# A change to a kernel

A Trainium2 kernel in raw Bass. Each change is traced through the code before it is run; then its result is given, and at the end why.

## The inputs

From the reference program:

~~~python
kernel_name = 'mk_hybrid_d1_jaxref_r8_4eb415'
~~~

The reference program's inputs, by name, type and shape:

~~~text
L0_attn_a_x: float32 [8, 256, 128]
L0_attn_a_gamma: float32 [128]
L0_attn_a_Wq: float32 [128, 1024]
L0_attn_a_Wkv: float32 [128, 128]
L0_attn_a_q_scale: float32 [64]
L0_attn_a_k_scale: float32 [64]
L0_attn_a_null_kv: float32 [2, 2, 64]
L0_attn_a_Wout: float32 [1024, 128]
L0_attn_b_Wq: float32 [128, 128]
L0_attn_b_bq: float32 [128]
L0_attn_b_Wk: float32 [128, 128]
L0_attn_b_bk: float32 [128]
L0_attn_b_Wv: float32 [128, 128]
L0_attn_b_bv: float32 [128]
L0_ffn_gate_w: float32 [8, 128]
L0_ffn_expert_bias: float32 [8]
L0_ffn_w_up: float32 [8, 176, 128]
L0_ffn_w_down: float32 [8, 128, 176]
L0_ffn_shared_w_up: float32 [176, 128]
L0_ffn_shared_w_down: float32 [128, 176]
~~~

## The kernel

This version passes the check below. Parts that the changes do not touch are left out, as marked.

~~~python
from contextlib import ExitStack
import concourse.bass as bass
from concourse import mybir
P = 128
SEQS, SEQ, DIM = 8, 256, 128
TILES = SEQ // P
HEADS, DH = 16, 64
PAIRS = HEADS // 2
NULLS = 2
PREFIX = 64
EXPERTS, HID = 8, 176
REST = HID - P
# ... lines 13 to 17 left out
Q1 = SEQ - KEYS0
# ... lines 19 to 29 left out
SMALL = [("ident", P), ("nullpad", P), ("dsel", PAIRS // 2 * 32), ("ssel", 64), ("bv", P),
# ... lines 31 to 49 left out
    def count(self, per, k):
        if isinstance(self.value, int):
            return max(0, per * self.value + k)
        if (per, k) not in self.held:
            self.held[per, k] = self.eng.snap(self.value * per + k)
        return self.held[per, k]
# ... lines 56 to 64 left out
def hybrid_layer(nc, x_in, small_in, split_in, half_in, wq_in, wout_in, sdn_in, bsel_in, out, phases="AFBG"):
    ctx = ExitStack()
    with ctx:
        def sb(name, shape, dt=F32):
            return ctx.enter_context(nc.sbuf_tensor(name, shape, dt))
        def bank(name, shape=(P, 512), dt=F32):
            return ctx.enter_context(nc.psum_tensor(name, list(shape), dt))
        def sem(name):
            return ctx.enter_context(nc.semaphore(name))
        s_load_x = [sem(f"load_x{i}") for i in range(3)]
        s_attended = sem("attended")
        s_summed = sem("summed")
# ... lines 77 to 81 left out
        s_b_qT = sem("b_qT")
        s_b_qk = sem("b_qk")
        s_b_s = sem("b_s")
        s_b_v = sem("b_v")
        s_b_vb = sem("b_vb")
        s_b_z = sem("b_z")
        s_bn = sem("bn")
        s_bsel_ready = sem("bsel_ready")
        s_denT_psum = sem("denT_psum")
        s_den_chain = sem("den_chain")
        s_den_sb = sem("den_sb")
        s_down = sem("down")
        s_exp0 = sem("exp0")
        s_exp1 = sem("exp1")
        s_gate_chain = sem("gate_chain")
        s_gate_w = sem("gate_w")
        s_half_ready = sem("half_ready")
        s_hq = sem("hq")
        s_kT_psum = sem("kT_psum")
        s_k_hi = sem("k_hi")
        s_k_lo = sem("k_lo")
        s_kn = sem("kn")
        s_krn = sem("krn")
        s_kss = sem("kss")
        s_kv_chain = sem("kv_chain")
        s_kv_psum = sem("kv_psum")
        s_ln_rstd = sem("ln_rstd")
        s_ln_stats = sem("ln_stats")
        s_ln_ve = sem("ln_ve")
        s_load_bsel = sem("load_bsel")
        s_load_half = sem("load_half")
        s_load_sdn = sem("load_sdn")
        s_load_small = sem("load_small")
        s_load_split = sem("load_split")
        s_load_wout = sem("load_wout")
        s_load_wq = sem("load_wq")
        s_logits = sem("logits")
        s_masked0 = sem("masked0")
        s_masked1 = sem("masked1")
        s_masked2 = sem("masked2")
        s_max_chain = sem("max_chain")
        s_nT_hi = sem("nT_hi")
        s_nT_lo = sem("nT_lo")
        s_nT_psum = sem("nT_psum")
        s_neghalf = sem("neghalf")
        s_normed = sem("normed")
        s_o_bc = sem("o_bc")
        s_o_sb = sem("o_sb")
        s_on = sem("on")
        s_prep_dve = sem("prep_dve")
        s_q_bc = sem("q_bc")
        s_q_hi = sem("q_hi")
        s_q_lo = sem("q_lo")
        s_q_psum = sem("q_psum")
        s_q_taken = sem("q_taken")
        s_qk_scale = sem("qk_scale")
        s_qn = sem("qn")
        s_qss = sem("qss")
        s_qssT_psum = sem("qssT_psum")
        s_qss_psum = sem("qss_psum")
        s_rd2 = sem("rd2")
        s_rd2T = sem("rd2T")
        s_rd2T_psum = sem("rd2T_psum")
        s_relu = sem("relu")
        s_rn2 = sem("rn2")
        s_rn2T = sem("rn2T")
        s_rn2T_psum = sem("rn2T_psum")
        s_rsqrt_chain = sem("rsqrt_chain")
        s_rsum_chain = sem("rsum_chain")
        s_s0 = sem("s0")
        s_s1 = sem("s1")
        s_shift = sem("shift")
        s_split_parts = sem("split_parts")
        s_sq_shared = sem("sq_shared")
        s_stored = sem("stored")
        s_tT_hi = sem("tT_hi")
        s_tT_lo = sem("tT_lo")
        s_tT_psum = sem("tT_psum")
        s_tanh = sem("tanh")
        s_up = sem("up")
        s_wq_scaled = sem("wq_scaled")
        s_wq_hi = sem("wq_hi")
        s_wq_lo = sem("wq_lo")
        s_x_done = sem("x_done")
        s_xs = sem("xs")
        s_xsT = sem("xsT")
        s_xsT_psum = sem("xsT_psum")
        s_yT = sem("yT")
        s_yT_psum = sem("yT_psum")
        s_y_psum = sem("y_psum")
        s_zeros = sem("zeros")
        def alone(eng, seq):
            if not isinstance(seq.value, int):
                eng.nop(nofuse=True)
        x_all = sb("x_all", [P, SEQS * TILES, DIM])
        small = sb("small", [P, SMALL_N])
        split_w = sb("split_w", [P, SPLIT_N])
        split_hi = sb("split_hi", [P, SPLIT_N], F32R)
        split_lo = sb("split_lo", [P, SPLIT_N], F32R)
        half_w = sb("half_w", [P, HALF_N])
# ... lines 182 to 184 left out
        wq_lo = sb("wq_lo", [P, HEADS * DH], F32R)
        wout = sb("wout", [P, PAIRS, DIM])
        sdn = sb("sdn", [P, 2, DIM])
        bsel_w = sb("bsel_w", [P, PAIRS, P])
        bsel = sb("bsel", [P, PAIRS, P], F32R)
        neghalf = sb("neghalf", [P, 4])
        warm = sb("warm", [P, 1])
        qk_scale = sb("qk_scale", [P, 1])
        bound = sb("bound", [P, DH])
        bound_max = sb("bound_max", [P, 1])
        shift = sb("shift", [P, 1])
        def field(tile, at, name):
            a, b = at[name]
            return tile[:, a:b]
        def sm(name):
            return field(small, SMALL_AT, name)
        def hi_of(name):
            return field(split_hi, SPLIT_AT, name)
        def lo_of(name):
            return field(split_lo, SPLIT_AT, name)
        def hf(name):
            return field(half, HALF_AT, name)
        ident = sm("ident")
        dsel = sm("dsel").rearrange("p (r m) -> p r m", r=PAIRS // 2)
        ssel = sm("ssel").rearrange("p (u m) -> p u m", u=2)
        stats = sb("stats", [P, TILES, 6])
        mv = sb("mv", [P, 2, TILES, 2])
        ve = sb("ve", [P, 2, TILES])
        rstd = sb("rstd", [P, 2, TILES])
        normed = sb("normed", [P, 2, 2 * TILES, DIM])
        GAP = SEQ + P - NULLS
        nT_hi = sb("nT_hi", [P, NULLS + 2 * GAP], F32R)
        nT_lo = sb("nT_lo", [P, NULLS + 2 * GAP], F32R)
        kv = sb("kv", [P, 2, BLOCKS, 2 * DH])
        ksq = sb("ksq", [P, BLOCKS, DH])
        kss = sb("kss", [P, BLOCKS])
        krn = sb("krn", [P, BLOCKS])
        kn = sb("kn", [P, BLOCKS, 2 * DH])
        k_hi = sb("k_hi", [P, 2, BLOCKS, P], F32R)
        k_lo = sb("k_lo", [P, 2, BLOCKS, P], F32R)
        qsq = sb("qsq", [P, PAIRS, SEQ])
        qf = sb("qf", [P, PAIRS, SEQ])
        q2 = sb("q2", [P, 2, PAIRS, 2, SEQ], F32R)
        qss_sb = sb("qss_sb", [P, SEQ])
        nw = sb("nw", [P, 4, TILES, HEADS])
        rn2 = sb("rn2", [P, TILES, P], F32R)
        rn2T = sb("rn2T", [P, SEQ], F32R)
        p0 = sb("p0", [P, 4, 2, SEQ])
        p1 = sb("p1", [P, 4, 2, Q1])
        p2 = sb("p2", [P, PAIRS, 2, TAIL])
        o_sb = sb("o_sb", [P, 2, PAIRS, SEQ])
        den_sb = sb("den_sb", [P, SEQ])
        rd = sb("rd", [P, TILES, HEADS])
        rd2 = sb("rd2", [P, TILES, P], F32R)
        rd2T = sb("rd2T", [P, SEQ], F32R)
        yT_sb = sb("yT_sb", [P, SEQ])
        tT_hi = sb("tT_hi", [P, 2, SEQ], F32R)
        tT_lo = sb("tT_lo", [P, 2, SEQ], F32R)
        th = sb("th", [P, TILES, EXPERTS])
        score = sb("score", [P, TILES, EXPERTS])
        biased = sb("biased", [P, TILES, EXPERTS])
        top = sb("top", [P, TILES, 8])
        top_at = sb("top_at", [P, TILES, 8], U32)
        chosen = sb("chosen", [P, 2, TILES, EXPERTS])
        gate_w = sb("gate_w", [P, 2, TILES, EXPERTS])
        xs = sb("xs", [P, TILES, EXPERTS, DIM], BF16)
        xsT = sb("xsT", [P, 2, EXPERTS, SEQ], BF16)
        hr = sb("hr", [P, 12, SEQ], BF16)
        o_rows = o_sb[:].rearrange("p a c q -> p (a c q)")
        hq = o_rows[:, 0:12 * SEQ].bitcast(BF16).rearrange("p (a u q) -> p a u q", a=2, u=12)
        sr = sb("sr", [P, 2, SEQ])
        sq2 = o_rows[:, 12 * SEQ:16 * SEQ].rearrange("p (a u q) -> p a u q", a=2, u=2)
        qT = qsq[:, 0:2, :]
        kT = qsq[:, 2:4, :]
        vb = qsq[:, 4:6, :].rearrange("p a (t d) -> p a t d", t=TILES)
        smax = sb("smax", [P, TILES])
        nmax = sb("nmax", [P, TILES])
        prob = qf[:, 0:3, :].rearrange("p a b -> p (a b)").rearrange("p (a b) -> p a b", a=2)
        psums = sb("psums", [P, 2, TILES])
        rsum = sb("rsum", [P, TILES])
        probT = qf[:, 3:5, :].rearrange("p a b -> p (a b)")[:, 0:3 * P]
        banks = [bank(f"bank{i}") for i in range(8)]
        S0 = banks[0:2]
        S1, O, DEN, M0, M1, FIN = banks[2:8]
        END_BANKS = [S0[0], S0[1], S1, O]
        block = ctx.enter_context(nc.Block())
        @block.sync
        def _(sp):
            xv = x_in.rearrange("(b t p) d -> b p t d", t=TILES, p=P)
            ov = out.rearrange("(b t p) d -> b p t d", t=TILES, p=P)
            def x_load(b):
                sp.dma_start(x_all[:, TILES * b:TILES * (b + 1), :], xv[b]).then_inc(s_load_x[min(b, 2)], 16)
            x_load(0)
            sp.dma_start(small[:], small_in).then_inc(s_load_small, 16)
            sp.dma_start(split_w[:], split_in).then_inc(s_load_split, 16)
            sp.dma_start(wq[:], wq_in).then_inc(s_load_wq, 16)
            x_load(1)
            sp.dma_start(bsel_w[:], bsel_in).then_inc(s_load_bsel, 16)
# ... lines 283 to 293 left out
            return x_all[:, bass.ds(seq.value * TILES, TILES), :]
        def x_tile(seq, t):
            return x_all[:, bass.ds(seq.value * TILES + t, 1), :].rearrange("p a d -> p (a d)")
        def phase_steps(experts, causal):
            return (experts(0) if "F" in phases else None, causal() if "B" in phases else None,
                    experts(1) if "G" in phases else None)
        def over_sequences(eng, body):
            body(Seq(eng, 0, 0), False, 3)
            with eng.Fori(0, 2) as i:
                for h in range(1, 3):
                    body(Seq(eng, i * 2 + h, h % 2), True, 3)
            body(Seq(eng, SEQS - 3, 1), True, 2)
            body(Seq(eng, SEQS - 2, 0), True, 1)
            body(Seq(eng, SEQS - 1, 1), True, 0)
        def pool_rstd(pool, seq, per, k, eps):
            pool.wait_ge(s_ln_stats, seq.count(per, k))
            alone(pool, seq)
            nc.gpsimd.tensor_scalar(ve[:, seq.parity], mv[:, seq.parity, :, 1], eps, 1.0, ALU.add, ALU.mult).then_inc(s_ln_ve, 1)
            pool.wait_ge(s_ln_ve, seq.count(per, k))
            nc.gpsimd.tensor_tensor(rstd[:, seq.parity], ve[:, seq.parity], neghalf[:, 0:TILES], ALU.pow).then_inc(s_ln_rstd, 1)
        @block.gpsimd
        def _(pool):
            nc.gpsimd.memset(nT_hi[:].bitcast(F32), 0.0).then_inc(s_zeros, 1)
            nc.gpsimd.memset(nT_lo[:].bitcast(F32), 0.0).then_inc(s_zeros, 1)
            nc.gpsimd.memset(rn2[:].bitcast(F32), 0.0).then_inc(s_zeros, 1)
            nc.gpsimd.memset(rd2[:].bitcast(F32), 0.0).then_inc(s_zeros, 1)
            nc.gpsimd.memset(neghalf[:], -0.5).then_inc(s_neghalf, 1)
            pool.wait_ge(s_neghalf, 1)
            def k_norm(seq):
                pool.wait_ge(s_kss, seq.count(1, 1))
                nc.gpsimd.tensor_tensor(krn[:], kss[:], neghalf[:, 0:BLOCKS], ALU.pow).then_inc(s_krn, 1)
            def attend(seq, nxt, norm, after=None):
                for c in range(PAIRS):
                    buf = c % 4
                    pool.wait_ge(s_exp0, seq.count(PAIRS, c + 1))
                    alone(pool, seq)
                    for lo, n, base, step in ((0, PREFIX, PREFIX + NULLS - 1, 0), (PREFIX, KEYS0 - PREFIX, PREFIX + NULLS, 1)):
                        part = p0[:, buf, :, lo:lo + n]
                        last = nc.gpsimd.affine_select(out=part, in_=part, compare_op=ALU.is_ge, fill=0.0, base=base,
                                                       pattern=[[0, 2], [step, n]], channel_multiplier=-1)
                    last.then_inc(s_masked0, 1)
                    pool.wait_ge(s_exp1, seq.count(PAIRS, c + 1))
                    alone(pool, seq)
                    if c == ENDS:
                        nc.gpsimd.affine_select(out=p2[:], in_=p2[:], compare_op=ALU.is_ge, fill=0.0, base=0,
                                                     pattern=[[0, PAIRS], [0, 2], [1, TAIL]], channel_multiplier=-1).then_inc(s_masked2, 1)
                    part = p1[:, buf, :, 0:P]
                    nc.gpsimd.affine_select(out=part, in_=part, compare_op=ALU.is_ge, fill=0.0, base=0,
                                                 pattern=[[0, 2], [1, P]], channel_multiplier=-1).then_inc(s_masked1, 1)
                    if nxt and c == 1:
                        k_norm(seq.step(1))
                    if after and c in (1, 3, 4):
                        d = (1, 3, 4).index(c)
                        after.norm(Seq(pool, d, d % 2))
                    if norm and c == 2:
                        pool_rstd(pool, seq.step(2), 2, 1, LN_EPS)
                    if norm and c == 4:
                        pool_rstd(pool, seq.step(2), 2, 2, LN_EPS)
            def experts(n):
                def norm(seq):
                    pool_rstd(pool, seq, 1, (2 + 2 * n) * SEQS + 1, LN_EPS)
                def scale_inputs(seq):
                    pool.wait_ge(s_gate_w, seq.count(1, n * SEQS + 1))
                    pool.wait_ge(s_xsT_psum, seq.count(2, 2 * n * SEQS))
                    for t in range(TILES):
                        x_bc = normed[:, seq.parity, t, :].unsqueeze(1).to_broadcast([P, EXPERTS, DIM])
                        w_bc = gate_w[:, seq.parity, t, :].unsqueeze(2).to_broadcast([P, EXPERTS, DIM])
                        nc.gpsimd.tensor_tensor(xs[:, t], x_bc, w_bc, ALU.mult).then_inc(s_xs, 1)
                def shared_square(seq):
                    pool.wait_ge(s_relu, seq.count(7, 7 * n * SEQS + 1))
                    pool.wait_ge(s_y_psum, seq.count(1, (1 + n) * SEQS - 1))
                    nc.gpsimd.tensor_tensor(sq2[:, seq.parity], sr[:], sr[:], ALU.mult).then_inc(s_sq_shared, 1)
                def run(after):
                    def body(s, prev, ahead):
                        shared_square(s)
                        if ahead >= 3:
                            norm(s.step(3))
                        elif after:
                            after.norm(Seq(pool, 2 - ahead, ahead % 2))
                        if ahead >= 2:
                            scale_inputs(s.step(2))
                    over_sequences(pool, body)
                return Steps(norm=norm, scale_inputs=scale_inputs, run=run)
            def causal():
                def norm(seq):
                    pool_rstd(pool, seq, 1, 3 * SEQS + 1, LN_EPS)
                def run(after):
                    def body(s, prev, ahead):
                        if ahead >= 3:
                            norm(s.step(3))
                        elif after:
                            after.norm(Seq(pool, 2 - ahead, ahead % 2))
                        if after and ahead < 2:
                            after.scale_inputs(Seq(pool, 1 - ahead, 1 - ahead))
                    over_sequences(pool, body)
                return Steps(norm=norm, run=run)
            steps_f, steps_b, steps_g = phase_steps(experts, causal)
            first = Seq(pool, 0, 0)
# ... lines 392 to 414 left out
        def _(dve):
# ... lines 416 to 453 left out
            def kv_take(seq):
                par = seq.parity
                dve.wait_ge(s_kv_psum, seq.count(1, 1))
                dve.wait_ge(s_summed, seq.count(4, -4))
                nc.vector.tensor_copy(kv[:, par, 1:, :], M1[:, P:3 * P].rearrange("p (a b) -> p a b", a=2))
                tt(kv[:, par, 0, :], M1[:, 0:P], sm("nullpad"), ALU.add).then_inc(s_kv_chain, 1)
# ... lines 460 to 463 left out
                nc.vector.tensor_reduce(kss[:], ksq[:], AX.X, ALU.add).then_inc(s_kv_chain, 1)
# ... lines 465 to 480 left out
            def q_rsqrt(seq):
# ... lines 482 to 491 left out
                ts(y.bitcast(I32), t1.bitcast(I32), -1.0, float(0x5F3759DF), ALU.mult, ALU.add).then_inc(s_rsqrt_chain, 1)
                dve.wait_ge(s_rsqrt_chain, seq.count(13, 3))
                for step in range(3):
# ... lines 495 to 498 left out
                    nc.vector.scalar_tensor_tensor(y, t1, 1.5, y, op0=ALU.add, op1=ALU.mult).then_inc(s_rsqrt_chain, 1)
# ... lines 500 to 515 left out
            def den_take(seq):
                dve.wait_ge(s_summed, seq.count(4, 4))
                nc.vector.tensor_copy(den_sb[:], DEN[:, 0:SEQ])
                dve.wait_ge(s_o_sb, seq.count(4, 4))
                o = o_sb[:, seq.parity, :, SEQ - TAIL:SEQ]
                tail = DEN[:, SEQ:SEQ + PAIRS * TAIL].rearrange("p (a b) -> p a b", a=PAIRS)
                tt(o, o, tail, ALU.add).then_inc(s_den_sb, 1)
# ... lines 523 to 536 left out
            def add_y(seq):
                dve.wait_ge(s_y_psum, seq.count(1, 1))
                tt(x_of(seq), x_of(seq), FIN[:, SEQ:2 * SEQ].rearrange("p (t d) -> p t d", t=TILES), ALU.add).then_inc(s_x_done, 1)
# ... lines 540 to 595 left out
            def experts(n):
# ... lines 597 to 610 left out
                def choose(seq):
                    s = shifted(seq, off)
                    dve.wait_ge(s_tanh, s.count(1, 1))
                    ts(score[:], th[:], 0.5, 0.5, ALU.mult, ALU.add).then_inc(s_gate_chain, 1)
                    dve.wait_ge(s_gate_chain, s.count(6, 1))
                    tt(biased[:], score[:], sm("ebias").rearrange("p (t e) -> p t e", t=TILES), ALU.add).then_inc(s_gate_chain, 1)
# ... lines 617 to 632 left out
                    tt(chosen[:, 0], chosen[:, 0], chosen[:, 1], ALU.add).then_inc(s_gate_chain, 1)
# ... lines 634 to 643 left out
                def add(seq):
                    s = shifted(seq, SEQS + off)
                    dve.wait_ge(s_y_psum, s.count(1, 1))
                    tt(x_of(seq), x_of(seq), FIN[:, SEQ:2 * SEQ].rearrange("p (t d) -> p t d", t=TILES), ALU.add).then_inc(s_x_done, 1)
                def run(after):
                    def body(s, prev, ahead):
# ... lines 650 to 664 left out
                        if prev:
                            add(s.step(-1))
# ... lines 667 to 672 left out
                    add(Seq(dve, SEQS - 1, 1))
                return Steps(x_stats=x_stats, x_norm=x_norm, low=low, choose=choose, run=run)
            def causal():
# ... lines 676 to 688 left out
                def v_bias(seq):
# ... lines 690 to 692 left out
                    tt(vb[:, par], S1[:, 0:SEQ].rearrange("p (t d) -> p t d", t=TILES), bv, ALU.add).then_inc(s_b_vb, 1)
# ... lines 694 to 700 left out
                def add(seq):
# ... lines 702 to 706 left out
                    for t in range(TILES):
                        last = nc.vector.scalar_tensor_tensor(x_tile(seq, t), FIN[:, t * P:(t + 1) * P], rsum[:, t:t + 1],
                                                              x_tile(seq, t), op0=ALU.mult, op1=ALU.add)
                    last.then_inc(s_x_done, 1)
                def run(after):
                    def body(s, prev, ahead):
# ... lines 713 to 716 left out
                        if prev:
                            add(s.step(-1))
# ... lines 719 to 733 left out
                    add(Seq(dve, SEQS - 1, 1))
# ... lines 735 to 759 left out
            ts(bound_max[:], bound_max[:], -SIM_SCALE, EXP_ROOM, ALU.mult, ALU.add).then_inc(s_prep_dve, 1)
# ... lines 761 to 798 left out
        def _(act):
# ... lines 800 to 839 left out
            def attend(seq, prev, nxt, after=None):
                n, p = seq.step(1), seq.step(-1)
                for c in range(PAIRS):
                    buf = c % 4
                    act.wait_ge(s_s0, seq.count(PAIRS, c + 1))
                    act.wait_ge(s_summed, seq.count(4, c // 2 - 1))
                    activate(p0[:, buf], S0[c % 2][:].rearrange("p (h q) -> p h q", h=2), ACT.Exp, bias=shift[:, 0:1]).then_inc(s_exp0, 1)
# ... lines 847 to 850 left out
                    activate(p1[:, buf], S1[:, 0:2 * Q1].rearrange("p (h q) -> p h q", h=2), ACT.Exp,
# ... lines 852 to 880 left out
                        y_take(p)
                    if after:
                        if c == 3:
                            after.high(Seq(act, 0, 0))
                        if c == 5:
                            after.tanh(Seq(act, 0, 0))
                        if c == 6:
                            after.high(Seq(act, 1, 1))
            def experts(n):
                off = n * SEQS
                def shifted(seq, by):
                    return Seq(act, seq.value + by, seq.parity)
                def high(seq):
                    s = shifted(seq, n * 2 * SEQS)
                    act.wait_ge(s_tT_psum, s.count(1, 1))
                    act.wait_ge(s_up, shifted(seq, off).count(7, -13))
                    nc.scalar.copy(tT_hi[:, seq.parity], M0[:, 0:SEQ]).then_inc(s_tT_hi, 1)
                def tanh(seq):
                    s = shifted(seq, off)
                    act.wait_ge(s_logits, s.count(1, 1))
                    act.wait_ge(s_gate_w, s.count(1, 0))
                    activate(th[:], M0[:, SEQ:SEQ + TILES * EXPERTS].rearrange("p (t e) -> p t e", t=TILES), ACT.Tanh,
                                  scale=0.5).then_inc(s_tanh, 1)
                def xsT_take(seq, k):
                    s = shifted(seq, off)
                    act.wait_ge(s_xsT_psum, s.count(2, k + 1))
                    if k == 0:
                        act.wait_ge(s_up, s.count(7, -7))
                    nc.scalar.copy(xsT[:, seq.parity, 4 * k:4 * k + 4, :],
                                   (M1, DEN)[k][:].bitcast(BF16).rearrange("p (e q) -> p e q", e=4)).then_inc(s_xsT, 1)
                def relus(seq, us):
                    s = shifted(seq, off)
                    for u in us:
                        act.wait_ge(s_up, s.count(7, u + 1))
                        src = (S0[0], S0[1], S1, O)[u % 4][:].rearrange("p (a b) -> p a b", a=2)
                        if u:
                            act.wait_ge(s_hq, s.count(6, u - 6))
                            activate(hr[:, 2 * u - 2:2 * u, :], src, ACT.Relu).then_inc(s_relu, 1)
                        else:
                            act.wait_ge(s_sq_shared, s.count(1, 0))
                            activate(sr[:], src, ACT.Relu).then_inc(s_relu, 1)
                def y_take(seq):
                    act.wait_ge(s_down, shifted(seq, off).count(1, 1))
                    nc.scalar.copy(yT_sb[:], FIN[:, 0:SEQ]).then_inc(s_yT, 1)
                def run(after):
                    def body(s, prev, ahead):
                        if ahead >= 2:
                            high(s.step(2))
                        elif after:
                            after.high(Seq(act, 1 - ahead, 1 - ahead))
                        relus(s, [0])
                        if ahead >= 2:
                            tanh(s.step(2))
                        if ahead >= 1:
                            xsT_take(s.step(1), 0)
                            xsT_take(s.step(1), 1)
                        relus(s, range(1, 4))
                        if prev:
                            y_take(s.step(-1))
                        relus(s, range(4, 7))
                    over_sequences(act, body)
                    if after:
                        after.qk_bias(Seq(act, 0, 0))
                    y_take(Seq(act, SEQS - 1, 1))
                    if after:
                        after.exps(Seq(act, 0, 0))
                return Steps(high=high, tanh=tanh, xsT_take=xsT_take, run=run)
            def causal():
                def high(seq):
                    s = Seq(act, seq.value + SEQS, seq.parity)
                    act.wait_ge(s_tT_psum, s.count(1, 1))
                    act.wait_ge(s_b_v, seq.count(1, -1))
                    if isinstance(seq.value, int):
                        act.wait_ge(s_up, min(7 * SEQS, 7 * (SEQS - 2 + seq.value) + 1))
                    nc.scalar.copy(tT_hi[:, seq.parity], M0[:, 0:SEQ]).then_inc(s_tT_hi, 1)
                def qk_bias(seq):
                    act.wait_ge(s_b_qk, seq.count(1, 1))
                    activate(qT[:, seq.parity], S0[0][:, 0:SEQ], ACT.Identity, bias=sm("bq")).then_inc(s_b_qT, 1)
                    activate(kT[:, seq.parity], M1[:, 0:SEQ], ACT.Identity, bias=sm("bk")).then_inc(s_b_kT, 1)
                def exps(seq):
                    par = seq.parity
                    act.wait_ge(s_b_nmax, seq.count(1, 1))
                    act.wait_ge(s_b_z, seq.count(1, -1))
                    act.wait_ge(s_rsum_chain, seq.count(1, -1))
                    for t, (a, b) in enumerate(((0, P), (P, 3 * P))):
                        last = activate(prob[:, par, a:b], O[:, a:b], ACT.Exp, bias=nmax[:, t:t + 1], scale=CAUSAL_SCALE,
                                        accum_out=psums[:, par, t:t + 1])
                    last.then_inc(s_b_exp, 1)
                def probT_take(seq):
                    act.wait_ge(s_b_pT, seq.count(1, 1))
                    act.wait_ge(s_b_z, seq.count(1, 0))
                    nc.scalar.copy(probT[:], DEN[:, 0:3 * P]).then_inc(s_b_probT, 1)
                def run(after):
                    def body(s, prev, ahead):
                        if ahead >= 1:
                            qk_bias(s.step(1))
                        probT_take(s)
                        if ahead >= 2:
                            high(s.step(2))
                        elif after:
                            after.high(Seq(act, 1 - ahead, 1 - ahead))
                        if after and ahead < 2:
                            after.tanh(Seq(act, 1 - ahead, 1 - ahead))
                        if ahead >= 1:
                            exps(s.step(1))
                    over_sequences(act, body)
# ... lines 987 to 1030 left out
        def _(pe):
            def mm(out_, lhsT, rhs, start=True, stop=True):
                return nc.tensor.matmul(out_, lhsT, rhs, start=start, stop=stop, skip_group_check=True)
            def mm3(out_, l_hi, l_lo, r_hi, r_lo, start=True, stop=True):
                mm(out_, l_lo, r_hi, start, False)
                mm(out_, l_hi, r_lo, False, False)
                return mm(out_, l_hi, r_hi, False, stop)
# ... lines 1038 to 1049 left out
            def project_q(seq, k):
# ... lines 1051 to 1055 left out
                rows = slice(NULLS + GAP, NULLS + GAP + SEQ)
                for j in range(2):
                    c = slice((2 * k + j) * P, (2 * k + j + 1) * P)
                    last = mm3(dst[:, j * SEQ:(j + 1) * SEQ], wq_hi[:, c], wq_lo[:, c], nT_hi[:, rows], nT_lo[:, rows])
# ... lines 1060 to 1066 left out
            def q_squares(seq):
                pe.wait_ge(s_q_taken, seq.count(4, 4))
                for c in range(PAIRS):
                    g = c % 4
                    last = mm(M0[32 * g:32 * g + 32, 0:SEQ], ssel[:, c // 4, :], qsq[:, c, :], c < 4, c >= 4)
# ... lines 1072 to 1078 left out
                pe.wait_ge(s_rn2, seq.count(1, 1))
                for t in range(TILES):
                    last = nc.tensor.transpose(M0[:, t * P:(t + 1) * P], rn2[:, t, :].bitcast(F32), ident)
                last.then_inc(s_rn2T_psum, 1)
            def spread_rn(seq, k):
                pe.wait_ge(s_rn2T, seq.count(1, 1))
                if k == 0:
                    pe.wait_ge(s_k_lo, seq.count(1, 1))
                if k >= 2:
                    pe.wait_ge(s_qn, seq.count(4, k - 1))
                for j in range(2):
                    last = mm((M1, M0)[k % 2][:, j * SEQ:(j + 1) * SEQ], bsel[:, 2 * k + j, :], rn2T[:])
                last.then_inc(s_q_bc, 1)
            def sims0(seq, c):
                par = seq.parity
                pe.wait_ge(s_q_lo, seq.count(4, c // 2 + 1))
                pe.wait_ge(s_exp0, seq.count(PAIRS, c - 1))
                mm(S0[c % 2][:], k_lo[:, par, 0, :], q2[:, par, c], True, False)
                mm(S0[c % 2][:], k_hi[:, par, 0, :], q2[:, par, c], False, True).then_inc(s_s0, 1)
            def sims1(seq, c):
                par = seq.parity
                pe.wait_ge(s_exp1, seq.count(PAIRS, c))
                late = q2[:, par, c, :, SEQ - Q1:]
                mm(S1[:, 0:2 * Q1], k_lo[:, par, 1, :], late, True, False)
                last = mm(S1[:, 0:2 * Q1], k_hi[:, par, 1, :], late, False, True)
                if c == ENDS:
                    ends = q2[:, par].rearrange("p c h q -> p (c h) q")[:, :, SEQ - TAIL:]
                    dst = S1[:, 320:320 + HEADS * TAIL]
                    mm(dst, k_lo[:, par, 2, :], ends, True, False)
                    last = mm(dst, k_hi[:, par, 2, :], ends, False, True)
                last.then_inc(s_s1, 1)
            def weigh_pair(seq, c):
                par, at = seq.parity, (c % 2) * SEQ
                v = kv[:, par, :, DH:2 * DH]
                pe.wait_ge(s_masked0, seq.count(PAIRS, c + 1))
                if c % 2 == 0:
                    pe.wait_ge(s_o_sb, seq.count(4, c // 2))
                for h in range(2):
                    mm(O[DH * h:DH * h + DH, at:at + SEQ], v[:, 0, :], p0[:, c % 4, h, :], True, False)
                pe.wait_ge(s_masked1, seq.count(PAIRS, c + 1))
                for h in range(2):
                    last = mm(O[DH * h:DH * h + DH, at + SEQ - Q1:at + SEQ], v[:, 1, :], p1[:, c % 4, h, :], False, True)
                last.then_inc(s_attended, 1)
            def sum_pairs(seq, r):
                v = kv[:, seq.parity, :, DH:2 * DH]
                four = [(b, h, slice(64 * b + 32 * h, 64 * b + 32 * h + 32)) for b in range(2) for h in range(2)]
                if r == 0:
                    pe.wait_ge(s_den_sb, seq.count(1, 0))
                for b, h, rows in four:
                    mm(DEN[rows, 0:SEQ], dsel[:, r, :], p0[:, (2 * r + b) % 4, h, :], r == 0, False)
                for b, h, rows in four:
                    last = mm(DEN[rows, SEQ - Q1:SEQ], dsel[:, r, :], p1[:, (2 * r + b) % 4, h, :], False, False)
                if r == PAIRS // 2 - 1:
                    pe.wait_ge(s_masked2, seq.count(1, 1))
                    for row in range(PAIRS // 2):
                        for b, h, rows in four:
                            mm(DEN[rows, SEQ - TAIL:SEQ], dsel[:, row, :], p2[:, 2 * row + b, h, :], False, row == r)
                    for h in range(2):
                        last = mm(DEN[DH * h:DH * h + DH, SEQ:SEQ + PAIRS * TAIL], v[:, 2, :], p2[:, :, h, :])
                last.then_inc(s_summed, 1)
            def transpose_den(seq):
                pe.wait_ge(s_den_sb, seq.count(1, 1))
                for t in range(TILES):
                    last = nc.tensor.transpose(FIN[:, t * P:(t + 1) * P], den_sb[:, t * P:(t + 1) * P], ident)
                last.then_inc(s_denT_psum, 1)
            def transpose_rd(seq):
                pe.wait_ge(s_rd2, seq.count(1, 1))
                for t in range(TILES):
                    last = nc.tensor.transpose(FIN[:, SEQ + t * P:SEQ + (t + 1) * P], rd2[:, t, :].bitcast(F32), ident)
                last.then_inc(s_rd2T_psum, 1)
            def spread_rd(seq, k, dst=FIN):
                if k == 0:
                    pe.wait_ge(s_rd2T, seq.count(1, 1))
                elif dst is FIN:
                    pe.wait_ge(s_on, seq.count(4, k))
                for j in range(2):
                    last = mm(dst[:, j * SEQ:(j + 1) * SEQ], bsel[:, 2 * k + j, :], rd2T[:])
                last.then_inc(s_o_bc, 1)
            def project_out(seq, half_of):
                pe.wait_ge(s_on, seq.count(4, 4))
                for c in range(PAIRS // 2 * half_of, PAIRS // 2 * (half_of + 1)):
                    last = mm(FIN[:, 0:SEQ], wout[:, c, :], o_sb[:, seq.parity, c, :], c == 0, c == PAIRS - 1)
                if half_of == 1:
                    last.then_inc(s_yT_psum, 1)
            def transpose_y(seq):
                pe.wait_ge(s_yT, seq.count(1, 1))
                for t in range(TILES):
                    last = nc.tensor.transpose(FIN[:, SEQ + t * P:SEQ + (t + 1) * P], yT_sb[:, t * P:(t + 1) * P], ident)
                last.then_inc(s_y_psum, 1)
            def attend(seq, prev, nxt, after=None):
                n, p = seq.step(1), seq.step(-1)
                for c in range(PAIRS):
                    if c + 1 < PAIRS:
                        sims0(seq, c + 1)
                    if prev:
                        if 3 <= c <= 6:
                            spread_rd(p, c - 3)
                    if nxt:
                        if c == 0:
                            transpose_norms(n)
                        if c == 1:
# ... lines 1180 to 1240 left out
            def experts(n):
# ... lines 1242 to 1255 left out
                def transpose_xs(seq, t):
# ... lines 1257 to 1260 left out
                    for k, dst in ((0, M1), (1, DEN)):
                        d = dst[:].bitcast(BF16).rearrange("p (e q) -> p e q", e=4)
                        for e in range(4):
                            last = nc.tensor.transpose(d[:, e, t * P:(t + 1) * P], xs[:, t, 4 * k + e, :], hf("identb"))
                        if t == TILES - 1:
                            last.then_inc(s_xsT_psum, 1)
                wup = hf("wup").rearrange("p (e m) -> p e m", e=EXPERTS)
                wup_rest = hf("wup_rest").rearrange("p (e m) -> p e m", e=EXPERTS)
                wdn = half[:, HALF_AT["wdn"][0]:HALF_AT["wdn_rest"][1]].rearrange("p (u m) -> p u m", u=12)
                sup_hi = hi_of("sup").rearrange("p (k m) -> p k m", k=2)
                sup_lo = lo_of("sup").rearrange("p (k m) -> p k m", k=2)
                def up(seq, us):
                    s = shifted(seq, off)
                    par = seq.parity
                    for u in us:
                        dst = (S0[0], S0[1], S1, O)[u % 4]
                        pe.wait_ge(s_relu, s.count(7, u - 3 if u >= 4 else u - 2 if u < 3 else -3))
                        if u == 0:
                            pe.wait_ge(s_xsT, s.count(2, 2))
                        for j in range(2):
                            cols = slice(j * SEQ, (j + 1) * SEQ)
                            if 1 <= u <= 4:
                                e = 2 * u - 2 + j
                                last = mm(dst[:, cols], wup[:, e, :], xsT[:, par, e, :])
                            elif u:
                                for h in range(2):
                                    e = 4 * (u - 5) + 2 * j + h
                                    last = mm(dst[DH * h:DH * h + DH, cols], wup_rest[:, e, :], xsT[:, par, e, :])
                            else:
                                last = mm3(dst[:, cols], sup_hi[:, j, :], sup_lo[:, j, :], tT_hi[:, par], tT_lo[:, par])
                        last.then_inc(s_up, 1)
                def down(seq):
                    s = shifted(seq, off)
                    pe.wait_ge(s_hq, s.count(6, 6))
                    pe.wait_ge(s_x_done, s.count(1, (1 + n) * SEQS))
                    pe.wait_ge(s_sq_shared, s.count(1, 1))
                    for u in range(12):
                        mm(FIN[:, 0:SEQ], wdn[:, u, :], hq[:, seq.parity, u, :], u == 0, False)
                    for j in range(2):
                        last = mm(FIN[:, 0:SEQ], sdn[:, j, :], sq2[:, seq.parity, j, :], False, j == 1)
                    last.then_inc(s_down, 1)
                def y_rows(seq):
                    transpose_y(shifted(seq, SEQS + off))
                def run(after):
                    def body(s, prev, ahead):
                        if ahead >= 2:
                            norms(s.step(2))
                        elif after:
                            after.norms(Seq(pe, 1 - ahead, 1 - ahead))
                        up(s, [0])
                        if ahead >= 1:
                            transpose_xs(s.step(1), 0)
                        if ahead >= 2:
                            gate(s.step(2))
                        if ahead >= 1:
                            transpose_xs(s.step(1), 1)
                        up(s, range(1, 4))
                        if prev:
                            down(s.step(-1))
                        up(s, range(4, 6))
                        if prev:
                            y_rows(s.step(-1))
                        up(s, [6])
                    if n == 0:
                        pe.wait_ge(s_load_sdn, 16)
                    else:
                        pe.wait_ge(s_b_qT, SEQS)
                        pe.wait_ge(s_b_vb, SEQS)
                        pe.wait_ge(s_b_exp, SEQS)
                    over_sequences(pe, body)
                    if after:
                        after.project(Seq(pe, 0, 0))
                    down(Seq(pe, SEQS - 1, 1))
                    if after:
                        after.scores(Seq(pe, 0, 0))
                    y_rows(Seq(pe, SEQS - 1, 1))
                return Steps(norms=norms, gate=gate, transpose_xs=transpose_xs, run=run)
            def causal():
                def norms(seq):
                    if isinstance(seq.value, int):
                        pe.wait_ge(s_tanh, SEQS)
                    pe.wait_ge(s_tT_lo, Seq(pe, seq.value + SEQS, 0).count(1, 0))
                    transpose_norm(seq, SEQS, 3 * SEQS)
                def project(seq):
                    par = seq.parity
                    pe.wait_ge(s_tT_lo, Seq(pe, seq.value + SEQS, 0).count(1, 1))
                    pe.wait_ge(s_b_kT, seq.count(1, 0))
                    pe.wait_ge(s_b_qT, seq.count(1, 0))
                    if isinstance(seq.value, int):
                        pe.wait_ge(s_relu, 7 * SEQS)
                        pe.wait_ge(s_xsT, 2 * SEQS)
                    for dst, w in ((S0[0], "wqb"), (M1, "wkb")):
                        last = mm3(dst[:, 0:SEQ], hi_of(w), lo_of(w), tT_hi[:, par], tT_lo[:, par])
                    last.then_inc(s_b_qk, 1)
                    pe.wait_ge(s_b_vb, seq.count(1, 0))
                    for t in range(TILES):
                        cols = slice(t * P, (t + 1) * P)
                        last = mm3(S1[:, cols], tT_hi[:, par, cols], tT_lo[:, par, cols], hi_of("wvb"), lo_of("wvb"))
                    last.then_inc(s_b_v, 1)
                def scores(seq):
                    par = seq.parity
                    pe.wait_ge(s_b_qT, seq.count(1, 1))
                    pe.wait_ge(s_b_kT, seq.count(1, 1))
                    pe.wait_ge(s_b_exp, seq.count(1, 0))
                    mm(O[:, 0:P], hf("identb"), hf("maskb"), True, False)
                    mm(O[:, 0:P], qT[:, par, 0:P], kT[:, par, 0:P], False, True)
                    mm(O[:, P:3 * P], qT[:, par, P:], kT[:, par, :], True, False)
                    mm(O[:, 2 * P:3 * P], hf("identb"), hf("maskb"), False, True).then_inc(s_b_s, 1)
                def attend_causal(seq):
# ... lines 1370 to 1372 left out
                    for k in range(3):
                        last = nc.tensor.transpose(DEN[:, k * P:(k + 1) * P], prob[:, par, k * P:(k + 1) * P], ident)
                    last.then_inc(s_b_pT, 1)
                def weigh(seq):
# ... lines 1377 to 1380 left out
                    mm(FIN[:, 0:P], probT[:, 0:P], vb[:, par, 0, :])
                    mm(FIN[:, P:2 * P], probT[:, P:2 * P], vb[:, par, 0, :], True, False)
                    mm(FIN[:, P:2 * P], probT[:, 2 * P:], vb[:, par, 1, :], False, True).then_inc(s_b_z, 1)
# ... lines 1384 to 1450 left out
def pack(inputs):
# ... lines 1452 to 1464 left out
    dsel = np.zeros((P, PAIRS // 2, 32), np.float32)
    for r in range(PAIRS // 2):
        dsel[:, r, r] = 1
# ... lines 1468 to 1477 left out
    small = {
        "ident": np.eye(P, dtype=np.float32),
        "nullpad": rows_to(np.concatenate([nullkv[0], nullkv[1]], axis=1), P),
        "dsel": dsel.reshape(P, -1), "ssel": ssel.reshape(P, -1),
# ... lines 1482 to 1527 left out
~~~

## The check

Each version is built for the chip and then run in the instruction-level simulator with its race detector on. The run must end, and the outputs must be finite and agree with the reference within bounds. A version can fail by a data race, a semaphore race, a deadlock, NaN or inf, wrong values, a read of memory that it has not written, or a refusal by the build. The simulator fills memory that was never written with NaN and refuses most reads of bytes that still belong to an earlier tile.

## Change 1, to the kernel above

~~~diff
--- before.py
+++ after.py
@@ -129,6 +129,7 @@
         s_o_sb = sem("o_sb")
         s_on = sem("on")
         s_prep_dve = sem("prep_dve")
+        s_p_added = sem("p_added")
         s_q_bc = sem("q_bc")
         s_q_hi = sem("q_hi")
         s_q_lo = sem("q_lo")
@@ -231,6 +232,7 @@
         rn2T = sb("rn2T", [P, SEQ], F32R)
         p0 = sb("p0", [P, 4, 2, SEQ])
         p1 = sb("p1", [P, 4, 2, Q1])
+        p01 = sb("p01", [P, 4, 2, Q1])
         p2 = sb("p2", [P, PAIRS, 2, TAIL])
         o_sb = sb("o_sb", [P, 2, PAIRS, SEQ])
         den_sb = sb("den_sb", [P, SEQ])
@@ -340,6 +342,9 @@
                     part = p1[:, buf, :, 0:P]
                     nc.gpsimd.affine_select(out=part, in_=part, compare_op=ALU.is_ge, fill=0.0, base=0,
                                                  pattern=[[0, 2], [1, P]], channel_multiplier=-1).then_inc(s_masked1, 1)
+                    pool.wait_ge(s_masked1, seq.count(PAIRS, c + 1))
+                    pool.wait_ge(s_summed, seq.count(4, c // 2 - 1))
+                    nc.gpsimd.tensor_tensor(p01[:, buf], p0[:, buf, :, SEQ - Q1:], p1[:, buf], ALU.add).then_inc(s_p_added, 1)
                     if nxt and c == 1:
                         k_norm(seq.step(1))
                     if after and c in (1, 3, 4):
@@ -1125,9 +1130,10 @@
                 if r == 0:
                     pe.wait_ge(s_den_sb, seq.count(1, 0))
                 for b, h, rows in four:
-                    mm(DEN[rows, 0:SEQ], dsel[:, r, :], p0[:, (2 * r + b) % 4, h, :], r == 0, False)
+                    mm(DEN[rows, 0:SEQ - Q1], dsel[:, r, :], p0[:, (2 * r + b) % 4, h, 0:SEQ - Q1], r == 0, r == PAIRS // 2 - 1)
+                pe.wait_ge(s_p_added, seq.count(PAIRS, 2 * r + 2))
                 for b, h, rows in four:
-                    last = mm(DEN[rows, SEQ - Q1:SEQ], dsel[:, r, :], p1[:, (2 * r + b) % 4, h, :], False, False)
+                    last = mm(DEN[rows, SEQ - Q1:SEQ], dsel[:, r, :], p01[:, (2 * r + b) % 4, h, :], r == 0, False)
                 if r == PAIRS // 2 - 1:
                     pe.wait_ge(s_masked2, seq.count(1, 1))
                     for row in range(PAIRS // 2):
~~~

### Trace

1. Hunks in order.
 - a: new semaphore `s_p_added`.
 - b: new SBUF tensor `p01`, [P, 4, 2, Q1] F32.
 - c: Pool `attend` gains two waits (`s_masked1`, `s_summed`) and an add of `p0[:, buf, :, SEQ - Q1:]` and `p1[:, buf]` into `p01[:, buf]`.
 - d: PE `sum_pairs` narrows the p0 matmuls to DEN columns 0:SEQ-Q1, waits on `s_p_added`, and feeds `p01` into columns SEQ-Q1:SEQ with `r == 0` as its start flag, formerly False.

2. Sizes. KEYS0 is in a line left out; `Q1 = SEQ - KEYS0`, so SEQ-Q1 = KEYS0. The slice `p1[:, buf, :, 0:P]` needs Q1 at least 128, and `2 * Q1` must end by column 320 of S1, so Q1 lies in 128..160 and KEYS0 in 96..128. With NULLS = 2, 126 and 130 are plausible; nothing below needs the exact value. `p01` takes about 4 KiB per partition; the total cannot be formed, because SPLIT_N, HALF_N and SMALL_N are hidden.

3. Does the Pool add read settled data? p0's masks cover columns 0:KEYS0 only, while the add reads from KEYS0 up, bytes written by the activation behind `pool.wait_ge(s_exp0, ...)`. p1's mask ends with `.then_inc(s_masked1, 1)`, now waited at c+1, and its columns past P come from the activation behind `s_exp1`. Both inputs and the output are F32 in SBUF, which Pool may access.

4. Is `p01` overwritten early? Buffer c%4. At c=4, `seq.count(4, c // 2 - 1)` asks for 1: the sum r=0, which read buffers 0 and 1, is complete. At c=6 it asks for 2, so r=1 is complete. For the next sequence at c=0 it asks for 4·seq-1, so r=2 of the previous one (pairs 4, 5) has finished; at c=2 for 4·seq, r=3. Every reuse is covered.

5. Can ACT overwrite p0 or p1 under the Pool add? ACT's write to p0 at c waits for the same `s_summed` count, and sum r now follows `s_p_added` at 2r+2, which postdates the add. The p1 activation follows that wait on the same queue. This chain orders both.

6. Is there a cycle? PE at r waits for 2r+2 adds; Pool at c=2r+1 asks for r-1 sums, meaning r=0..r-2. For r=0 that count clamps to 0 in the first sequence; for r=3, c=7 asks for 2. ACT already imposes the same summed count before exp0. The call order of `sum_pairs` is left out, but the new edges ask for nothing later than that count, so no cycle shows.

7. What do the start flags do to DEN? On r=0 the first loop writes `DEN[rows, 0:SEQ - Q1]` with start True for each of four 32-row quadrants. Then the second loop writes `DEN[rows, SEQ - Q1:SEQ]` with start True on the same quadrants. The Trainium skill's PSUM page says a first_mm matmul clears the written bits, not the data, over the whole 2 KiB bank on the quadrants it writes. DEN is one bank. So after r=0, columns 0:KEYS0 hold data with clear bits.

8. On r=1 the first loop uses start False over 0:KEYS0. Bits are clear, so it overwrites and sets them; r=2 and r=3 accumulate. `dsel[:, r, r] = 1` makes column r the only nonzero one, so r=1 writes zeros into row 0 of every quadrant, exactly where r=0's sums lived. The right-hand columns are sound: their bits were set at r=0 and r=1..3 and the tail add with False. The old code avoided this by one start covering 0:SEQ, with the p1 matmuls False.

9. Consequence: rows 0, 32, 64 and 96 of DEN, the denominators of pairs 0 and 1 (four heads), are exactly 0 for queries 0..KEYS0-1. `den_take` copies them to `den_sb`, `transpose_den` carries them on, and a tensor `rd` is formed per head. The lines that form it are left out, but names and flow indicate a reciprocal: 1/0 gives inf. `spread_rd` then multiplies `bsel` by `rd2T` over all partitions; zero times inf gives NaN, reaching other heads as well. A guard on the denominator, if hidden there, would turn this into finite wrong values.

10. Weighing. Synchronisation holds in the printed lines; space is unproven. The certain fault, on every schedule, is the second start clearing the first group's bits in DEN, losing the r=0 denominators. A zero denominator most likely surfaces as inf or NaN on the way; wrong finite values are the next candidate.

Verdict before the run: it produces NaN or inf (chance of passing: 4 in 100).

### Result

The version produced NaN or inf.

~~~text
NonfiniteError: rd has 504 nonfinite elements, 12.3046875%
~~~

## Trying a fix

Steps 7 to 9 found it: the `p01` matmul's `r == 0` start clears the bits of the first group. The 504 elements of `rd`, out of P·TILES·HEADS = 4096, are four heads times 126 queries, so KEYS0 is 126. The second group needs False.

~~~diff
--- before.py
+++ after.py
@@ -1134,5 +1134,5 @@
                 pe.wait_ge(s_p_added, seq.count(PAIRS, 2 * r + 2))
                 for b, h, rows in four:
-                    last = mm(DEN[rows, SEQ - Q1:SEQ], dsel[:, r, :], p01[:, (2 * r + b) % 4, h, :], r == 0, False)
+                    last = mm(DEN[rows, SEQ - Q1:SEQ], dsel[:, r, :], p01[:, (2 * r + b) % 4, h, :], False, False)
                 if r == PAIRS // 2 - 1:
                     pe.wait_ge(s_masked2, seq.count(1, 1))
~~~

At r = 0 the `p0` start clears the bits of the whole bank in each quadrant. The `p01` matmul then overwrites its own columns without a start, and both column groups accumulate from r = 1. The patch adds no wait and no space. The remaining risk is a race or deadlock around `s_p_added` in later sequences, which the early stop may have hidden; the printed counts cover each reuse. Chance of passing: 91 in 100.

The patched version passed the check.

The pass confirms that removing the second start cures the fault in the simulator; the patched version was not run on a chip. The patch takes back only that start flag, which is False again as it was for the p1 matmuls before the change; the add, the waits and the narrowed p0 matmuls stay. Reading KEYS0 from the `rd` count rests on the left-out line that forms `rd`, so 126 is likely rather than printed. Issuing the `p01` loop first, as sole holder of the start, would also do, but the `p0` matmuls would then follow the `s_p_added` wait.

## Why change 1 failed

The deciding rule is from the Trainium skill's PSUM page: a matmul with first_mm clears the written bits, not the data, of the whole bank on each quadrant it writes. Before the change one start covered `DEN[rows, 0:SEQ]`, and the p1 matmuls had False, so they added onto bits already set.

A chip would lose the same r = 0 sums: the page gives the clearing as measured on trn2, with no error raised. The failing version was not run on one.

The trace in hindsight. The forecast was right, and steps 7 and 8 decided it.

The message supports step 9, which rested on the left-out line forming `rd` and on a guessed reciprocal. Step 9's spread of NaN to other heads was not seen, since the check stopped at `rd`. Step 6 rested partly on the left-out call order of `sum_pairs`; the patched version keeps the new waits and passed, so no deadlock or race showed there, and `p01` fitted the space that step 2 could not total.

To carry over. When accumulation groups share a PSUM bank, as after a split into column ranges, check that no matmul carries the start flag in a quadrant of that bank where another group has begun and still has passes to come.
